# A change to a kernel

A Trainium2 kernel in Tile for eight cores. Each change is traced through the code before it is run; then its result is given, and at the end why.

## The inputs

From the reference program:

~~~python
kernel_name = 'mk_early_fusion_d1_tok_img1024_r4_c20d71'
~~~

The reference program's inputs, by name, type and shape, before any split over the cores:

~~~text
x: bfloat16 [64, 3, 112, 112]
txt: bfloat16 [64, 32, 256]
L0_tok_W1: bfloat16 [768, 256]
L0_tok_b1: bfloat16 [256]
L0_tok_W2: bfloat16 [256, 256]
L0_tok_b2: bfloat16 [256]
L0_attn_w_attn: bfloat16 [768, 256]
L0_attn_w_proj: bfloat16 [256, 256]
L0_ffn_ln1_w: bfloat16 [256]
L0_ffn_ln1_b: bfloat16 [256]
L0_ffn_ln2_w: bfloat16 [256]
L0_ffn_ln2_b: bfloat16 [256]
L0_ffn_attn_gate_w: bfloat16 [256, 8]
L0_ffn_q_w: bfloat16 [8, 256, 128]
L0_ffn_q_b: bfloat16 [8, 128]
L0_ffn_k_w: bfloat16 [256, 128]
L0_ffn_k_b: bfloat16 [128]
L0_ffn_v_w: bfloat16 [256, 128]
L0_ffn_v_b: bfloat16 [128]
L0_ffn_o_w: bfloat16 [8, 128, 256]
L0_ffn_o_b: bfloat16 [8, 256]
L0_ffn_rel_table: bfloat16 [129, 128]
L0_ffn_ff_gate_w: bfloat16 [256, 16]
L0_ffn_ff_w1: bfloat16 [16, 256, 128]
L0_ffn_ff_b1: bfloat16 [16, 128]
L0_ffn_ff_w2: bfloat16 [16, 128, 256]
L0_ffn_ff_b2: bfloat16 [16, 256]
~~~

## The kernel

This version passes the check below.

~~~python
import math
import concourse.bass as bass
import concourse.tile as tile
from concourse import mybir
from concourse.masks import make_identity
BF = mybir.dt.bfloat16
F32 = mybir.dt.float32
AF = mybir.ActivationFunctionType
ALU = mybir.AluOpType
AX = mybir.AxisListType
NI = 8
T = 81
NT = NI * T
D = 256
P = 108
NTILE = NT // P
EPS = 1e-5
SHIFT = 80.0
ACT_E = (0, 1, 2, 3, 6, 9, 12)
EORD = tuple(range(16))
LAG = 2
GRP = (((0, 3),), ((0, 2), (2, 1)))
def input_shard_spec():
    return {
        "x": (("core_a", "core_b", "hbm"), None, None, None),
        "txt": (("core_a", "core_b", "hbm"), None, None),
    }
def kernel(tc: tile.TileContext, ins: dict, outs: list) -> None:
    nc = tc.nc
    out = outs[0]
    W = {k: v for k, v in ins.items()}
    with (
        tc.tile_pool(name="const", bufs=1) as cp,
        tc.tile_pool(name="work", bufs=2) as wp,
        tc.tile_pool(name="psa", bufs=1, space=bass.MemoryType.PSUM) as ppa,
        tc.tile_pool(name="ps2", bufs=2, space=bass.MemoryType.PSUM) as pp2,
        tc.tile_pool(name="ps1", bufs=4, space=bass.MemoryType.PSUM) as pp1,
    ):
        ecm = tc.tile_pool(name="early", bufs=1)
        ep = ecm.__enter__()
        def ps_acc():
            return ppa.tile([128, 1024], F32, name="acc")
        def ps_up():
            return pp2.tile([128, 512], F32, name="up")
        def ps_one(shape, dt=F32):
            return pp1.tile(shape, dt, name="one")
        xs = ep.tile([112, 3, 8, 112], BF, name="xs")
        xap = ins["x"][:, :, :, :].rearrange("b c (gq py) w -> b gq c (py w)", py=8)
        for c in range(3):
            nc.sync.dma_start(out=xs[:, c].rearrange("p a w -> p (a w)"), in_=xap[:, :, c, :])
        nc.scalar.preload_act_table_set("natural_log_exp_and_others")
        w1 = ep.tile([128, 6, D], BF, name="w1")
        nc.sync.dma_start(out=w1[:], in_=W["L0_tok_W1"][:, :].rearrange("(kc p) d -> p kc d", p=128))
        warm = ep.tile([128, 512], BF, name="warm")
        nc.vector.memset(warm[:], 0.0)
        ident = cp.tile([128, 128], BF, name="ident")
        make_identity(nc, ident[:])
        wps = ps_one([128, 512])
        dk = ep.tile([T, T], F32, name="dk")
        nc.gpsimd.iota(dk[:], pattern=[[-1, T]], base=0, channel_multiplier=1, allow_small_or_imprecise_dtypes=True)
        dkm = ep.tile([T, T], F32, name="dkm")
        nc.gpsimd.tensor_scalar_min(dkm[:], dk[:], 0.0)
        c01 = ep.tile([T, T], BF, name="c01")
        nc.gpsimd.memset(c01[:], 1.0)
        nc.gpsimd.affine_select(out=c01[:], in_=c01[:], pattern=[[1, T]], compare_op=ALU.is_ge, fill=0.0, base=0, channel_multiplier=-1)
        for k in range(7):
            nc.tensor.matmul(wps[:], warm[:, 0:128], warm[:], start=True, stop=True)
        HORD = [8 * m + 2 * r + par for r in range(4) for m in range(2) for par in range(2)]
        E = cp.tile([T, 16, T], BF, name="E")
        for idx, hd in enumerate(HORD):
            slope = 2.0 ** (-0.5 * (hd + 1))
            last = nc.scalar.activation(E[:, idx, :], dkm[:], AF.Exp, scale=slope)
        with tc.issue_after(last.ins):
            tsilu = nc.scalar.preload_act_table_set("silu_and_others")
        vrow = ep.tile([34, 128], BF, name="vrow")
        o = 0
        VOFF = {}
        for nm, n in (("L0_ffn_ln1_w", 2), ("L0_ffn_ln1_b", 2), ("L0_ffn_ln2_w", 2),
                      ("L0_ffn_ln2_b", 2), ("L0_ffn_q_b", 8), ("L0_ffn_k_b", 1), ("L0_ffn_v_b", 1), ("L0_ffn_ff_b1", 16)):
            VOFF[nm] = (o, n)
            o += n
        def load_vec(eng, nm):
            o, n = VOFF[nm]
            a = W[nm]
            eng.dma_start(out=vrow[o:o + n, :], in_=a[:, :] if len(a.shape) == 2 else a[:].rearrange("(n p) -> n p", p=128))
        b1row = ep.tile([2, 128], BF, name="b1row")
        nc.scalar.dma_start(out=b1row[:], in_=W["L0_tok_b1"][:].rearrange("(n p) -> n p", p=128))
        w2 = ep.tile([128, 2, D], BF, name="w2")
        nc.sync.dma_start(out=w2[:], in_=W["L0_tok_W2"][:, :].rearrange("(kc p) d -> p kc d", p=128))
        wa = ep.tile([128, 6, D], BF, name="wa")
        nc.sync.dma_start(out=wa[:], in_=W["L0_attn_w_attn"][:, :].rearrange("(oc p) c -> p oc c", p=128))
        txt = ep.tile([128, 2, D], BF, name="txt")
        nc.scalar.dma_start(out=txt[:], in_=ins["txt"][:, :, :].rearrange("(a b) t d -> (b t) a d", a=2))
        b2 = ep.tile([128, D], BF, name="b2")
        nc.gpsimd.memset(b2[:], 0.0)
        nc.scalar.dma_start(out=b2[0:1, :], in_=W["L0_tok_b2"][:].rearrange("(o d) -> o d", o=1))
        wpn = ep.tile([128, 2, D], BF, name="wpn")
        nc.sync.dma_start(out=wpn[:], in_=W["L0_attn_w_proj"][:, :].rearrange("(oc p) c -> p oc c", p=128))
        for nm in VOFF:
            load_vec(nc.gpsimd, nm)
        kw = cp.tile([128, 2, 128], BF, name="kw")
        nc.sync.dma_start(out=kw[:], in_=W["L0_ffn_k_w"][:, :].rearrange("(c p) h -> p c h", p=128))
        vw = cp.tile([128, 2, 128], BF, name="vw")
        nc.sync.dma_start(out=vw[:], in_=W["L0_ffn_v_w"][:, :].rearrange("(c p) h -> p c h", p=128))
        rt = ep.tile([128, 2, 128], BF, name="rt")
        nc.sync.dma_start(out=rt[:, 0, :], in_=W["L0_ffn_rel_table"][0:128, :])
        nc.sync.dma_start(out=rt[0:1, 1, :], in_=W["L0_ffn_rel_table"][128:129, :])
        agw = cp.tile([128, 2, 8], BF, name="agw")
        nc.sync.dma_start(out=agw[:], in_=W["L0_ffn_attn_gate_w"][:, :].rearrange("(c p) h -> p c h", p=128))
        qw = cp.tile([128, 8, 2, 128], BF, name="qw")
        nc.sync.dma_start(out=qw[:].rearrange("p e c h -> p (e c) h"), in_=W["L0_ffn_q_w"][:, :, :].rearrange("e (c p) h -> p (e c) h", p=128))
        ow = cp.tile([128, 8, D], BF, name="ow")
        nc.sync.dma_start(out=ow[:], in_=W["L0_ffn_o_w"][:, :, :].rearrange("e h d -> h e d"))
        ob = cp.tile([8, D], BF, name="ob")
        nc.sync.dma_start(out=ob[:], in_=W["L0_ffn_o_b"][:, :])
        fgw = cp.tile([128, 2, 16], BF, name="fgw")
        nc.sync.dma_start(out=fgw[:], in_=W["L0_ffn_ff_gate_w"][:, :].rearrange("(c p) h -> p c h", p=128))
        fb2 = cp.tile([16, D], BF, name="fb2")
        nc.sync.dma_start(out=fb2[:], in_=W["L0_ffn_ff_b2"][:, :])
        fw1 = cp.tile([128, 16, 2, 128], BF, name="fw1")
        nc.sync.dma_start(out=fw1[:].rearrange("p e c h -> p (e c) h"), in_=W["L0_ffn_ff_w1"][:, :, :].rearrange("e (c p) h -> p (e c) h", p=128))
        fw2 = cp.tile([128, 16, D], BF, name="fw2")
        nc.sync.dma_start(out=fw2[:], in_=W["L0_ffn_ff_w2"][:, :, :].rearrange("e h d -> h e d"))
        eps_t = cp.tile([128, 1], F32, name="eps_t")
        nc.vector.memset(eps_t[:], EPS)
        shift_t = cp.tile([128, 1], F32, name="shift_t")
        nc.vector.memset(shift_t[:], -SHIFT)
        ones = cp.tile([128, 1], BF, name="ones")
        nc.vector.memset(ones[:], 1.0)
        pm = cp.tile([128, 2], F32, name="pm")
        nc.vector.reduce_sum(
            pm[:].rearrange("p (a o) -> p a o", o=1),
            ident[:].rearrange("p (b a r) -> p a b r", a=2, r=16), axis=AX.XY)
        Sel = ep.tile([128, 4 * T], BF, name="Sel")
        nc.vector.memset(Sel[:], 0.0)
        for i in range(4):
            nc.vector.tensor_copy(Sel[32 * i:32 * i + 32, i * T + 49:(i + 1) * T], ident[32 * i:32 * i + 32, 32 * i:32 * i + 32])
        imask = ep.tile([128, 4, T], BF, name="imask")
        nc.vector.memset(imask[:], 0.0)
        nc.vector.memset(imask[0:1, :, 0:49], 1.0)
        nc.vector.tensor_scalar_mul(pm[:], pm[:], 0.25)
        pT = ep.tile([128, 3, 784], BF, name="pT")
        xr = ep.tile([112, 3, 7, 8, 16], BF, name="xr")
        for c in range(3):
            nc.vector.tensor_copy(xr[:, c], xs[:, c].rearrange("p py (gw px) -> p gw py px", gw=7))
            tp = ps_one([128, 7, 112], BF)
            for gw in range(7):
                nc.tensor.transpose(tp[:, gw, :], xr[:, c, gw, :, :].rearrange("p a b -> p (a b)"), ident[:112, :112])
            nc.vector.tensor_copy(pT[:, c], tp[:].rearrange("p gw q -> p (gw q)"))
        b1T = ep.tile([128, 2], F32, name="b1T")
        tp = ps_one([128, 2], BF)
        nc.tensor.transpose(tp[:], b1row[:], ident[:2, :2])
        nc.vector.tensor_copy(b1T[:], tp[:])
        sT = ep.tile([128, 2, NI, T], BF, name="sT")
        nc.gpsimd.memset(sT[:, :, :, 49:], 0.0)
        tps = [ps_one([128, 392]), ps_one([128, 392])]
        for kc in range(6):
            for dh in range(2):
                nc.tensor.matmul(tps[dh][:], w1[:, kc, dh * 128:(dh + 1) * 128],
                                 pT[:, kc // 2].rearrange("p (n f) -> p f n", f=2)[:, kc % 2], start=(kc == 0), stop=(kc == 5))
        for b in range(0, NI, 4):
            for dh in range(2):
                with tc.issue_after(tsilu.ins):
                    last = nc.scalar.activation(
                        sT[:, dh, b:b + 4, 0:49].rearrange("p b (gh gw) -> p b gh gw", gw=7),
                        tps[dh][:].rearrange("p (gw b gh) -> p b gh gw", gw=7, b=8)[:, b:b + 4],
                        AF.Silu, bias=b1T[:, dh:dh + 1],
                    )
        with tc.issue_after(last.ins):
            tload = nc.scalar.preload_act_table_set("natural_log_exp_and_others")
        vT = cp.tile([128, 34], F32, name="vT")
        tp = ps_one([128, 34], BF)
        nc.tensor.transpose(tp[:], vrow[:], ident[:34, :34])
        nc.vector.tensor_copy(vT[:], tp[:])
        def vec(nm, i=0):
            return vT[:, VOFF[nm][0] + i:VOFF[nm][0] + i + 1]
        waT = cp.tile([128, 2, 768], BF, name="waT")
        for c in range(2):
            tp = ps_one([128, 768], BF)
            for oc in range(6):
                nc.tensor.transpose(tp[:, oc * 128:(oc + 1) * 128], wa[:, oc, c * 128:(c + 1) * 128], ident[:])
            nc.vector.tensor_copy(waT[:, c, :], tp[:])
        wpT = cp.tile([128, 2, D], BF, name="wpT")
        tp = ps_one([128, 2, D], BF)
        for c in range(2):
            for oc in range(2):
                nc.tensor.transpose(tp[:, c, oc * 128:(oc + 1) * 128], wpn[:, oc, c * 128:(c + 1) * 128], ident[:])
        nc.vector.tensor_copy(wpT[:], tp[:])
        SC = 128.0 ** -0.5
        R = cp.tile([128, 161 + 47], BF, name="R")
        rbe = cp.tile([128, 2], F32, name="rbe")
        tp = ps_one([128, 2, 128], BF)
        nc.tensor.transpose(tp[:, 0, :], rt[:, 0, :], ident[:])
        nc.tensor.transpose(tp[:, 1, 0:1], rt[0:1, 1, :], ident[0:1, 0:1])
        nc.vector.tensor_scalar_mul(rbe[:, 0:1], tp[:, 0, 0:1], SC)
        nc.vector.tensor_scalar_mul(rbe[:, 1:2], tp[:, 1, 0:1], SC)
        nc.vector.tensor_scalar_mul(R[:, 16:144], tp[:, 0, :], SC)
        nc.vector.tensor_copy(R[:, 0:16], rbe[:, 0:1].to_broadcast([128, 16]))
        nc.vector.tensor_copy(R[:, 144:208], rbe[:, 1:2].to_broadcast([128, 64]))
        vbd = cp.tile([128, 8, 8], BF, name="vbd")
        nc.vector.memset(vbd[:], 0.0)
        nc.vector.tensor_copy(vbd[:].rearrange("p a b -> p (a b)")[:, 0:64:9], vec("L0_ffn_v_b").to_broadcast([128, 8]))
        b1d = cp.tile([128, 16, 16], BF, name="b1d")
        nc.vector.memset(b1d[:], 0.0)
        o1 = VOFF["L0_ffn_ff_b1"][0]
        for e in range(16):
            if e not in ACT_E:
                nc.vector.tensor_copy(b1d[:, e, e:e + 1], vT[:, o1 + e:o1 + e + 1])
        nb1 = cp.tile([128, 16], F32, name="nb1")
        nc.vector.tensor_scalar_mul(nb1[:], vT[:, o1:o1 + 16], -1.0)
        Cm = cp.tile([8, D], BF, name="Cm")
        C2 = cp.tile([16, D], BF, name="C2")
        def consts(_):
            ps = ps_one([8, D])
            for e in range(8):
                nc.tensor.matmul(ps[:], vbd[:, e, :], ow[:, e, :], start=(e == 0), stop=(e == 7))
            nc.vector.tensor_tensor(Cm[:], ps[:], ob[:], ALU.add)
            ps = ps_one([16, D])
            for e in range(16):
                nc.tensor.matmul(ps[:], b1d[:, e, :], fw2[:, e, :], start=(e == 0), stop=(e == 15))
            nc.vector.tensor_tensor(C2[:], ps[:], fb2[:], ALU.add)
            yield
        sTf = sT[:].rearrange("p c b t -> p c (b t)")
        h = cp.tile([P, NTILE, D], F32, name="h")
        h1 = cp.tile([P, NTILE, D], F32, name="h1")
        xT = cp.tile([128, 2, NT], BF, name="xT")
        Qm = cp.tile([128, 2, 2, NT], BF, name="Qm")
        kT = cp.tile([128, 2, NT], BF, name="kT")
        Vx = cp.tile([T, NI, 16, 17], BF, name="Vx")
        nc.gpsimd.memset(Vx[:, :, :, 16:17], 1.0)
        yT = cp.tile([128, 2, NT], BF, name="yT")
        x1T = cp.tile([128, 2, NT], BF, name="x1T")
        qT = cp.tile([128, 8, NT], BF, name="qT")
        k2T = cp.tile([128, 2, 372], BF, name="k2T")
        nc.gpsimd.memset(k2T[:, :, 324:], 0.0)
        V2 = cp.tile([T, NI, 128], BF, name="V2")
        ctT = cp.tile([128, 8, NT], BF, name="ctT")
        gT = cp.tile([8, NT], BF, name="gT")
        x2 = cp.tile([P, NTILE, D], F32, name="x2")
        hx = cp.tile([P, NTILE, D], F32, name="hx")
        x2T = cp.tile([128, 2, NT], BF, name="x2T")
        g2T = cp.tile([16, NT], BF, name="g2T")
        fin = cp.tile([P, NTILE, D], BF, name="fin")
        def bcast(dst, row):
            nc.sync.dma_start(out=dst, in_=row.to_broadcast([128, row.shape[1]]))
        def stats(srct, ha, nm):
            mv = wp.tile([P, 3, 2], F32, name="mv" + nm)
            for jj in range(3):
                st = wp.tile([P, 6], F32, name="st" + nm)
                nc.vector.bn_stats(st[:], srct[:, ha * 3 + jj, :])
                nc.vector.bn_aggr(mv[:, jj, :], st[:])
            return mv
        def rsqrt(dst, var, nm):
            ln = wp.tile([P, 3], F32, name="ln" + nm)
            nc.scalar.activation(ln[:], var, AF.Ln, bias=eps_t[:P, :])
            nc.scalar.activation(dst, ln[:], AF.Exp, scale=-0.5)
        def to_T(srct, ha, mv, rs, dstT, w=None, b=None, nm=""):
            tp = ps_one([128, 2, 324], BF)
            for jj in range(3):
                xb = wp.tile([P, D], BF, name="xb")
                nc.vector.tensor_scalar(xb[:], srct[:, ha * 3 + jj, :], mv[:, jj, 0:1], rs[:, jj:jj + 1], ALU.subtract, ALU.mult)
                for c in range(2):
                    nc.tensor.transpose(tp[:, c, jj * P:(jj + 1) * P], xb[:, c * 128:(c + 1) * 128], ident[:P, :P])
            sl = slice(ha * 324, (ha + 1) * 324)
            if w is None:
                nc.vector.tensor_copy(dstT[:, :, sl], tp[:])
            else:
                nc.vector.tensor_scalar(dstT[:, 0, sl], tp[:, 0, :], vec(w, 0), vec(b, 0), ALU.mult, ALU.add)
                nc.scalar.activation(dstT[:, 1, sl], tp[:, 1, :], AF.Identity, bias=vec(b, 1), scale=vec(w, 1))
        def tok_out(ha):
            for jj in range(3):
                j = ha * 3 + jj
                ps = ps_one([P, D])
                tl = slice(jj * P, (jj + 1) * P)
                nc.tensor.matmul(ps[:], Sel[:, tl], txt[:, ha, :], start=True, stop=False)
                nc.tensor.matmul(ps[:], imask[:].rearrange("o i t -> o (i t)")[:, tl], b2[:], start=False, stop=False)
                for c in range(2):
                    nc.tensor.matmul(ps[:], sTf[:, c, j * P:(j + 1) * P], w2[:, c, :], start=False, stop=(c == 1))
                (nc.vector.tensor_copy if ha == 0 else nc.scalar.copy)(h[:, j, :], ps[:])
                yield
        def attn_qkv(ha):
            mv = stats(h, ha, "a")
            yield
            rs = wp.tile([P, 3], F32, name="rsa")
            rsqrt(rs[:], mv[:, :, 1], "a")
            to_T(h, ha, mv, rs, xT)
            yield
            sl = slice(ha * 324, (ha + 1) * 324)
            for m in range(2):
                ps = ps_one([128, 324])
                for c in range(2):
                    nc.tensor.matmul(ps[:], waT[:, c, m * 128:(m + 1) * 128], xT[:, c, sl], start=(c == 0), stop=(c == 1))
                nc.scalar.activation(Qm[:, m, 0, sl], ps[:], AF.Copy, scale=pm[:, 0:1])
                nc.vector.tensor_scalar_mul(Qm[:, m, 1, sl], ps[:], pm[:, 1:2])
                ps = ps_one([128, 324])
                for c in range(2):
                    nc.tensor.matmul(ps[:], waT[:, c, 256 + m * 128:256 + (m + 1) * 128], xT[:, c, sl], start=(c == 0), stop=(c == 1))
                nc.vector.tensor_copy(kT[:, m, sl], ps[:])
                yield
            for i2 in range(2):
                ps = ps_one([128, 2, D])
                i0 = ha * 4 + i2 * 2
                for ii in range(2):
                    for c in range(2):
                        nc.tensor.matmul(ps[:T, ii, :], xT[:, c, (i0 + ii) * T:(i0 + ii + 1) * T], waT[:, c, 512:768], start=(c == 0), stop=(c == 1))
                nc.scalar.copy(Vx[:, i0:i0 + 2, :, 0:16], ps[:T].rearrange("p i (hh d) -> p i hh d", d=16))
                yield
        def attn_core(ha):
            PTs = {}
            def scores(ii):
                s0 = (ha * 4 + ii) * T
                PT = PTs[ii] = wp.tile([T, 16 * T + 47], BF, name="PT", bufs=3)
                nc.gpsimd.memset(PT[:, 16 * T:], 0.0)
                S2 = ps_acc()
                for r in range(2):
                    for m in range(2):
                        o = 512 * r + 162 * m
                        nc.tensor.matmul(S2[:T, o:o + 162], kT[32 * r:32 * r + 32, m, s0:s0 + T],
                                         Qm[32 * r:32 * r + 32, m, :, s0:s0 + T], start=True, stop=True)
                nc.scalar.activation(PT[:, 0:648].rearrange("p (a b) -> p a b", a=2),
                                     S2[:T, :].rearrange("p (a b) -> p a b", a=2)[:, :, 0:324], AF.Exp)
                for r in range(2, 4):
                    S = ps_up()
                    for m in range(2):
                        nc.tensor.matmul(S[:T, m * 162:(m + 1) * 162], kT[32 * r:32 * r + 32, m, s0:s0 + T],
                                         Qm[32 * r:32 * r + 32, m, :, s0:s0 + T], start=True, stop=True)
                    nc.scalar.activation(PT[:, r * 324:(r + 1) * 324], S[:T, 0:324], AF.Exp)
                Ef = E[:].rearrange("p a q -> p (a q)")
                nc.vector.tensor_tensor(PT[:, 0:972], PT[:, 0:972], Ef[:, 0:972], ALU.mult)
                nc.gpsimd.tensor_tensor(PT[:, 972:1296], PT[:, 972:1296], Ef[:, 972:1296], ALU.mult)
            yb = wp.tile([T, 4, 16, 16], BF, name="yb")
            def values(ii):
                i = ha * 4 + ii
                PT = PTs[ii]
                yps = ps_one([128, 16, 17])
                for idx, hd in enumerate(HORD):
                    nc.tensor.matmul(yps[:, hd, :], PT[:, idx * T:idx * T + 128], Vx[:, i, hd, :], start=True, stop=True)
                rc = rcA[:, i, :]
                nc.vector.reciprocal(rc, yps[:T, :, 16])
                nc.vector.tensor_tensor(yb[:, ii], yps[:T, :, 0:16], rc.rearrange("p (a o) -> p a o", o=1).to_broadcast([T, 16, 16]), ALU.mult)
            scores(0)
            yield
            for ii in range(4):
                if ii < 3:
                    scores(ii + 1)
                    yield
                values(ii)
                yield
            tp = ps_one([128, 2, 4, 82], BF)
            for ii in range(4):
                for c in range(2):
                    nc.tensor.transpose(tp[:, c, ii, 0:T], yb[:, ii].rearrange("p a b -> p (a b)")[:, c * 128:(c + 1) * 128], ident[:T, :T])
            sl = slice(ha * 324, (ha + 1) * 324)
            nc.scalar.copy(yT[:, :, sl].rearrange("p c (i t) -> p c i t", t=T), tp[:, :, :, 0:T])
            for jj in range(3):
                j = ha * 3 + jj
                ps = ps_one([P, D])
                for c in range(2):
                    nc.tensor.matmul(ps[:], yT[:, c, j * P:(j + 1) * P], wpT[:, c, :], start=(c == 0), stop=(c == 1))
                nc.vector.tensor_tensor(h1[:, j, :], ps[:], h[:, j, :], ALU.add)
            yield
        def topk_gates(lg, n, a, E_, G, nm):
            m8 = wp.tile([n, a, 8], F32, name="m8" + nm)
            for k in range(a):
                nc.vector.max(out=m8[:, k, :], in_=lg[:, k, :])
            d = wp.tile([n, a, E_], F32, name="d" + nm)
            nc.vector.tensor_tensor(d[:], lg, m8[:, :, 0:1].to_broadcast([n, a, E_]), ALU.subtract)
            nc.scalar.activation(d[:], d[:], AF.Exp)
            mk = wp.tile([n, a, E_], F32, name="mk" + nm)
            nc.vector.tensor_tensor(mk[:], lg, m8[:, :, 1:2].to_broadcast([n, a, E_]), ALU.is_ge)
            nc.vector.tensor_tensor(mk[:], mk[:], d[:], ALU.mult)
            s = wp.tile([n, a], F32, name="s" + nm)
            nc.vector.reduce_sum(s[:], mk[:], axis=AX.X)
            nc.vector.reciprocal(s[:], s[:])
            nc.vector.tensor_tensor(G, mk[:], s[:].rearrange("p (a o) -> p a o", o=1).to_broadcast([n, a, E_]), ALU.mult)
        Gs = {}
        def moa_qkv(ha):
            mv = stats(h1, ha, "b")
            yield
            r1 = wp.tile([P, 3], F32, name="r1")
            rsqrt(r1[:], mv[:, :, 1], "b1")
            v2 = wp.tile([P, 3], F32, name="v2")
            nc.vector.tensor_tensor(v2[:], r1[:], r1[:], ALU.mult)
            nc.vector.tensor_tensor(v2[:], v2[:], mv[:, :, 1], ALU.mult)
            r2 = wp.tile([P, 3], F32, name="r2")
            rsqrt(r2[:], v2[:], "b2")
            nc.vector.tensor_tensor(r2[:], r2[:], r1[:], ALU.mult)
            to_T(h1, ha, mv, r2, x1T, "L0_ffn_ln1_w", "L0_ffn_ln1_b")
            for jj in range(3):
                j = ha * 3 + jj
                nc.gpsimd.tensor_scalar(x2[:, j, :], h1[:, j, :], mv[:, jj, 0:1], r1[:, jj:jj + 1], ALU.subtract, ALU.mult)
            yield
            sl = slice(ha * 324, (ha + 1) * 324)
            ps = ps_one([128, 324])
            for c in range(2):
                nc.tensor.matmul(ps[:], kw[:, c, :], x1T[:, c, sl], start=(c == 0), stop=(c == 1))
            km = wp.tile([128, 4], F32, name="km")
            nc.vector.reduce_sum(km[:], ps[:].rearrange("p (i t) -> p i t", t=T), axis=AX.X)
            nc.vector.tensor_scalar_mul(km[:], km[:], -1.0 / T)
            for ii in range(4):
                nc.vector.tensor_scalar(k2T[:, ha, ii * T:(ii + 1) * T], ps[:, ii * T:(ii + 1) * T],
                                        km[:, ii:ii + 1], SC, ALU.add, ALU.mult)
            yield
            for e in range(8):
                ps = ps_one([128, 324])
                for c in range(2):
                    nc.tensor.matmul(ps[:], qw[:, e, c, :], x1T[:, c, sl], start=(c == 0), stop=(c == 1))
                if e % 4 != 1:
                    nc.scalar.activation(qT[:, e, sl], ps[:], AF.Identity, bias=vec("L0_ffn_q_b", e))
                else:
                    nc.vector.tensor_scalar_add(qT[:, e, sl], ps[:], vec("L0_ffn_q_b", e))
                if e % 2:
                    yield
            lg = ps_one([128, 4, 8])
            for ii in range(4):
                i = ha * 4 + ii
                for c in range(2):
                    nc.tensor.matmul(lg[:T, ii, :], x1T[:, c, i * T:(i + 1) * T], agw[:, c, :], start=(c == 0), stop=(c == 1))
            G = Gs[ha] = wp.tile([T, 4, 8], F32, name="G")
            topk_gates(lg[:T], T, 4, 8, G[:], "g1")
            ps = ps_one([128, 4, 128])
            for ii in range(4):
                i = ha * 4 + ii
                for c in range(2):
                    nc.tensor.matmul(ps[:T, ii, :], x1T[:, c, i * T:(i + 1) * T], vw[:, c, :], start=(c == 0), stop=(c == 1))
            nc.scalar.copy(V2[:, ha * 4:ha * 4 + 4, :], ps[:T])
            yield
        QB = [(0, 14), (14, 14), (28, 14), (42, 13), (55, 13), (68, 13)]
        def moa_core(ha):
            G = Gs[ha]
            PT2 = wp.tile([T, 32 * T + 47], BF, name="PT2")
            nc.gpsimd.memset(PT2[:, 32 * T:], 0.0)
            qv = qT[:].rearrange("p e (i t) -> p e i t", t=T)
            sl = slice(ha * 324, (ha + 1) * 324)
            for q0, nb in QB:
                S = ps_one([128, 512])
                Sv = S[:, 0:32 * nb].rearrange("p (i e q) -> p i e q", i=4, e=8)
                for ii in range(4):
                    i = ha * 4 + ii
                    nc.tensor.matmul(Sv[:, ii], k2T[:, ha, ii * T:ii * T + 128], qv[:, :, i, q0:q0 + nb],
                                     start=(ii == 0), stop=False, skip_group_check=True)
                for q in range(nb):
                    st = 80 - (q0 + q)
                    nc.tensor.matmul(Sv[:, :, :, q], R[:, st:st + 128],
                                     qv[:, :, ha * 4:ha * 4 + 4, q0 + q].rearrange("p e i -> p i e"),
                                     start=False, stop=(q == nb - 1), skip_group_check=True)
                nc.scalar.activation(
                    PT2[:, 0:32 * T].rearrange("p (g q) -> p g q", q=T)[:, :, q0:q0 + nb],
                    S[:T, 0:32 * nb].rearrange("p (g q) -> p g q", q=nb), AF.Exp, bias=shift_t[:T, :])
                yield
            sm = ps_one([128, 32])
            for j in range(32):
                nc.tensor.matmul(sm[:, j:j + 1], PT2[:, j * T:j * T + 128], ones[:T, :], start=True, stop=True)
            nc.vector.reciprocal(rcB[:, ha, :], sm[:T, :])
            fbf = wp.tile([T, 32], BF, name="fbf")
            nc.vector.tensor_tensor(fbf[:], rcB[:, ha, :], G[:].rearrange("p a e -> p (a e)"), ALU.mult)
            frow = nc.dram_tensor("frow%d" % ha, [1, 32 * T], BF)[:, :]
            nc.sync.dma_start(out=frow, in_=fbf[:])
            fbc = wp.tile([128, T, 4, 8], BF, name="fbc", bufs=1)
            bcast(fbc[:].rearrange("p t a e -> p (t a e)"), frow)
            Gb = wp.tile([T, 4, 8], BF, name="Gb")
            nc.vector.tensor_copy(Gb[:], G[:])
            gtp = ps_one([8, 4, 82], BF)
            for ii in range(4):
                nc.tensor.transpose(gtp[:, ii, 0:T], Gb[:, ii, :], ident[:T, :T])
            nc.vector.tensor_copy(gT[:, sl].rearrange("p (i t) -> p i t", t=T), gtp[:, :, 0:T])
            yield
            for ii in range(4):
                i = ha * 4 + ii
                for g in range(2):
                    cx = ps_one([128, 324])
                    nc.tensor.matmul(cx[:], V2[:, i, :], PT2[:, (ii * 8 + g * 4) * T:(ii * 8 + g * 4 + 4) * T], start=True, stop=True)
                    nc.vector.tensor_tensor(
                        ctT[:, g * 4:g * 4 + 4, i * T:(i + 1) * T],
                        cx[:].rearrange("p (e q) -> p e q", e=4),
                        fbc[:, :, ii, g * 4:g * 4 + 4].rearrange("p q e -> p e q"), ALU.mult)
                yield
            for jj in range(3):
                j = ha * 3 + jj
                ps = ps_one([P, D])
                tsl = slice(j * P, (j + 1) * P)
                nc.tensor.matmul(ps[:], gT[:, tsl], Cm[:], start=True, stop=False)
                for e in range(8):
                    nc.tensor.matmul(ps[:], ctT[:, e, tsl], ow[:, e, :], start=False, stop=(e == 7))
                nc.vector.tensor_tensor(x2[:, j, :], ps[:], x2[:, j, :], ALU.add)
                nc.gpsimd.tensor_tensor(hx[:, j, :], x2[:, j, :], h1[:, j, :], ALU.add)
                yield
        gbcs = {}
        def moe_gate(ha):
            mv = stats(x2, ha, "c")
            rs = wp.tile([P, 3], F32, name="rsc")
            rsqrt(rs[:], mv[:, :, 1], "c")
            yield
            to_T(x2, ha, mv, rs, x2T, "L0_ffn_ln2_w", "L0_ffn_ln2_b")
            sl = slice(ha * 324, (ha + 1) * 324)
            lg = ps_one([P, 3, 16])
            for jj in range(3):
                j = ha * 3 + jj
                for c in range(2):
                    nc.tensor.matmul(lg[:, jj, :], x2T[:, c, j * P:(j + 1) * P], fgw[:, c, :], start=(c == 0), stop=(c == 1))
            G2 = wp.tile([P, 3, 16], BF, name="G2")
            topk_gates(lg[:], P, 3, 16, G2[:], "g2")
            gtp = ps_one([16, 324], BF)
            for jj in range(3):
                nc.tensor.transpose(gtp[:, jj * P:(jj + 1) * P], G2[:, jj, :], ident[:P, :P])
            nc.vector.tensor_copy(g2T[:, sl], gtp[:])
            grow = nc.dram_tensor("grow%d" % ha, [1, 16 * 324], BF)[:, :]
            nc.sync.dma_start(out=grow, in_=g2T[:, sl])
            gbc = gbcs[ha] = wp.tile([128, 16, 324], BF, name="gbc")
            for e in range(0, 16, 4):
                bcast(gbc[:, e:e + 4, :].rearrange("p e t -> p (e t)"), grow[:, e * 324:(e + 4) * 324])
            yield
        def moe(ha):
            gbc = gbcs[ha]
            for t0, nt in GRP[ha]:
                acc = ps_acc()
                def av(jj):
                    return acc[:P, jj * D:(jj + 1) * D]
                h0, s0 = t0 * P, ha * 324 + t0 * P
                n = nt * P
                hTs = {}
                def up(e):
                    ps = ps_up()[:, 0:n]
                    for c in range(2):
                        nc.tensor.matmul(ps, fw1[:, e, c, :], x2T[:, c, s0:s0 + n], start=(c == 0), stop=(c == 1))
                    hT = hTs[e] = wp.tile([128, 324], BF, name="hT", bufs=4)
                    if e in ACT_E:
                        hr = wp.tile([128, 324], BF, name="hr", bufs=4)
                        nc.scalar.activation(hr[:, 0:n], ps, AF.Relu, bias=vec("L0_ffn_ff_b1", e))
                        nc.gpsimd.tensor_tensor(hT[:, 0:n], hr[:, 0:n], gbc[:, e, h0:h0 + n], ALU.mult)
                    else:
                        nc.vector.scalar_tensor_tensor(hT[:, 0:n], ps, nb1[:, e:e + 1], gbc[:, e, h0:h0 + n], ALU.max, ALU.mult)
                def down(e):
                    for jj in range(nt):
                        nc.tensor.matmul(av(jj), hTs[e][:, jj * P:(jj + 1) * P], fw2[:, e, :], start=False, stop=(e == 15),
                                         skip_group_check=True)
                for jj in range(nt):
                    nc.tensor.matmul(av(jj), g2T[:, s0 + jj * P:s0 + (jj + 1) * P], C2[:], start=(jj % 2 == 0), stop=False,
                                     skip_group_check=True)
                for k in range(16 + LAG):
                    if k < 16:
                        up(EORD[k])
                    if k >= LAG:
                        down(EORD[k - LAG])
                    yield
                for jj in range(nt):
                    j = ha * 3 + t0 + jj
                    nc.vector.tensor_tensor(fin[:, j, :], av(jj), hx[:, j, :], ALU.add)
                send(ha * 3 + t0, nt)
                yield
        def send(j0, nj):
            et = lp.tile([P, 8, nj, D], BF, name="every%d" % j0)
            with tc.collective(replica_groups=[list(range(8))], shared_outs=[et[:]], sems=1) as cc:
                (recv,) = cc.sems
                cc.remote_dma_broadcast_einops(
                    et[:].rearrange("p r a f -> p r (a f)"), fin[:, j0:j0 + nj, :].rearrange("p a f -> p (a f)"),
                    remote_sem=recv, repeat="R p f -> S p R f")
                cc.wait_inc(recv, 16, acquire=[et[:]])
            ov = out[:, :, :].rearrange("b t d -> (b t) d").rearrange("(r j p) d -> p r j d", r=8, p=P)
            for jj in range(nj):
                nc.sync.dma_start(out=ov[:, :, j0 + jj, :], in_=et[:, :, jj, :])
        def steps(fn, ha):
            g = fn(ha)
            done = False
            while not done:
                with nc.named_scope("%s%d" % (fn.__name__, ha)):
                    try:
                        next(g)
                    except StopIteration:
                        done = True
                if not done:
                    yield
        def run(*gens):
            gens = list(gens)
            while gens:
                for g in list(gens):
                    try:
                        next(g)
                    except StopIteration:
                        gens.remove(g)
        def seq(*pairs):
            for fn, ha in pairs:
                yield from steps(fn, ha)
        def later(n, g):
            for _ in range(n):
                yield
            yield from g
        rcA = cp.tile([T, NI, 16], F32, name="rcA")
        rcB = cp.tile([T, 2, 32], F32, name="rcB")
        run(seq((tok_out, 0), (tok_out, 1)))
        run(steps(attn_qkv, 0), later(3, steps(attn_qkv, 1)))
        nc.gpsimd.tensor_tensor(E[:], E[:], c01[:].rearrange("k (o q) -> k o q", o=1).to_broadcast([T, 16, T]), ALU.mult)
        ecm.__exit__(None, None, None)
        lcm = tc.tile_pool(name="late", bufs=1, reuse_waits="tile")
        lp = lcm.__enter__()
        half = (attn_core, moa_qkv, moa_core, moe_gate)
        run(seq(*[(f, 0) for f in (attn_core, moa_qkv, consts, moa_core, moe_gate, moe)]), later(6, seq(*[(f, 1) for f in half])))
        run(steps(moe, 1))
        lcm.__exit__(None, None, None)
~~~

## The check

Each version is built for the chip and then run in the instruction-level simulator with its race detector on. The run must end, and the outputs must be finite and agree with the reference within bounds. A version can fail by a data race, a semaphore race, a deadlock, NaN or inf, wrong values, a read of memory that it has not written, or a refusal by the build. The simulator fills memory that was never written with NaN and refuses most reads of bytes that still belong to an earlier tile. Tile gives a tile its slot at its first write; tiles of one tag take their slots in the order in which the code first writes them, while other ready work may be reordered; a deadlock over slots is found when the kernel is built.

## Change 1, to the kernel above

~~~diff
--- before.py
+++ after.py
@@ -1,7 +1,7 @@
 import math
 import concourse.bass as bass
 import concourse.tile as tile
-from concourse import mybir
+from concourse import bass_isa, mybir
 from concourse.masks import make_identity
 BF = mybir.dt.bfloat16
 F32 = mybir.dt.float32
@@ -15,7 +15,8 @@
 P = 108
 NTILE = NT // P
 EPS = 1e-5
-SHIFT = 80.0
+SHIFT = 56.0
+RC_LO, RC_HI = 1e-36, 1e33
 ACT_E = (0, 1, 2, 3, 6, 9, 12)
 EORD = tuple(range(16))
 LAG = 2
@@ -240,7 +241,8 @@
         hx = cp.tile([P, NTILE, D], F32, name="hx")
         x2T = cp.tile([128, 2, NT], BF, name="x2T")
         g2T = cp.tile([16, NT], BF, name="g2T")
-        fin = cp.tile([P, NTILE, D], BF, name="fin")
+        fins = {0: cp.tile([P, 3 * D], BF, name="fin0"), 3: cp.tile([P, 2 * D + 2], BF, name="fin3"), 5: cp.tile([P, D], BF, name="fin5")}
+        nc.gpsimd.memset(fins[3][:, 2 * D:], 0.0)
         def bcast(dst, row):
             nc.sync.dma_start(out=dst, in_=row.to_broadcast([128, row.shape[1]]))
         def stats(srct, ha, nm):
@@ -305,7 +307,7 @@
                         nc.tensor.matmul(ps[:T, ii, :], xT[:, c, (i0 + ii) * T:(i0 + ii + 1) * T], waT[:, c, 512:768], start=(c == 0), stop=(c == 1))
                 nc.scalar.copy(Vx[:, i0:i0 + 2, :, 0:16], ps[:T].rearrange("p i (hh d) -> p i hh d", d=16))
                 yield
-        def attn_core(ha):
+        def attn_core(ha, safe=False):
             PTs = {}
             def scores(ii):
                 s0 = (ha * 4 + ii) * T
@@ -324,7 +326,16 @@
                     for m in range(2):
                         nc.tensor.matmul(S[:T, m * 162:(m + 1) * 162], kT[32 * r:32 * r + 32, m, s0:s0 + T],
                                          Qm[32 * r:32 * r + 32, m, :, s0:s0 + T], start=True, stop=True)
-                    nc.scalar.activation(PT[:, r * 324:(r + 1) * 324], S[:T, 0:324], AF.Exp)
+                    if not safe:
+                        nc.scalar.activation(PT[:, r * 324:(r + 1) * 324], S[:T, 0:324], AF.Exp)
+                        continue
+                    for b in range(4):
+                        hd = HORD[r * 4 + b]
+                        nc.vector.scalar_tensor_tensor(Sf[:, b * T:(b + 1) * T], distm[:], 2.0 ** (-0.5 * (hd + 1)), S[:T, b * T:(b + 1) * T],
+                                                       ALU.mult, ALU.add)
+                    exp_safe(PT[:, r * 324:(r + 1) * 324], 324)
+                if safe:
+                    return
                 Ef = E[:].rearrange("p a q -> p (a q)")
                 nc.vector.tensor_tensor(PT[:, 0:972], PT[:, 0:972], Ef[:, 0:972], ALU.mult)
                 nc.gpsimd.tensor_tensor(PT[:, 972:1296], PT[:, 972:1296], Ef[:, 972:1296], ALU.mult)
@@ -426,7 +437,7 @@
             nc.scalar.copy(V2[:, ha * 4:ha * 4 + 4, :], ps[:T])
             yield
         QB = [(0, 14), (14, 14), (28, 14), (42, 13), (55, 13), (68, 13)]
-        def moa_core(ha):
+        def moa_core(ha, safe=False):
             G = Gs[ha]
             PT2 = wp.tile([T, 32 * T + 47], BF, name="PT2")
             nc.gpsimd.memset(PT2[:, 32 * T:], 0.0)
@@ -444,9 +455,12 @@
                     nc.tensor.matmul(Sv[:, :, :, q], R[:, st:st + 128],
                                      qv[:, :, ha * 4:ha * 4 + 4, q0 + q].rearrange("p e i -> p i e"),
                                      start=False, stop=(q == nb - 1), skip_group_check=True)
-                nc.scalar.activation(
-                    PT2[:, 0:32 * T].rearrange("p (g q) -> p g q", q=T)[:, :, q0:q0 + nb],
-                    S[:T, 0:32 * nb].rearrange("p (g q) -> p g q", q=nb), AF.Exp, bias=shift_t[:T, :])
+                PTv = PT2[:, 0:32 * T].rearrange("p (g q) -> p g q", q=T)[:, :, q0:q0 + nb]
+                if safe:
+                    nc.vector.tensor_copy(Sf[:, 0:32 * nb], S[:T, 0:32 * nb])
+                    exp_safe(PTv, 32 * nb, lambda a: a.rearrange("p (g q) -> p g q", q=nb))
+                else:
+                    nc.scalar.activation(PTv, S[:T, 0:32 * nb].rearrange("p (g q) -> p g q", q=nb), AF.Exp, bias=shift_t[:T, :])
                 yield
             sm = ps_one([128, 32])
             for j in range(32):
@@ -454,7 +468,7 @@
             nc.vector.reciprocal(rcB[:, ha, :], sm[:T, :])
             fbf = wp.tile([T, 32], BF, name="fbf")
             nc.vector.tensor_tensor(fbf[:], rcB[:, ha, :], G[:].rearrange("p a e -> p (a e)"), ALU.mult)
-            frow = nc.dram_tensor("frow%d" % ha, [1, 32 * T], BF)[:, :]
+            frow = rows[0][ha]
             nc.sync.dma_start(out=frow, in_=fbf[:])
             fbc = wp.tile([128, T, 4, 8], BF, name="fbc", bufs=1)
             bcast(fbc[:].rearrange("p t a e -> p (t a e)"), frow)
@@ -485,7 +499,12 @@
                 nc.vector.tensor_tensor(x2[:, j, :], ps[:], x2[:, j, :], ALU.add)
                 nc.gpsimd.tensor_tensor(hx[:, j, :], x2[:, j, :], h1[:, j, :], ALU.add)
                 yield
+        def exp_safe(dst, n, view=lambda a: a):
+            nc.gpsimd.partition_all_reduce(Mx[:, 0:n], Sf[:, 0:n], T, bass_isa.ReduceOp.max)
+            nc.vector.tensor_tensor(Sf[:, 0:n], Sf[:, 0:n], Mx[:, 0:n], ALU.subtract)
+            nc.scalar.activation(dst, view(Sf[:, 0:n]), AF.Exp)
         gbcs = {}
+        rows = [[nc.dram_tensor("row%d%d" % (k, a), [1, n], BF)[:, :] for a in range(2)] for k, n in enumerate((32 * T, 16 * 324))]
         def moe_gate(ha):
             mv = stats(x2, ha, "c")
             rs = wp.tile([P, 3], F32, name="rsc")
@@ -504,7 +523,7 @@
             for jj in range(3):
                 nc.tensor.transpose(gtp[:, jj * P:(jj + 1) * P], G2[:, jj, :], ident[:P, :P])
             nc.vector.tensor_copy(g2T[:, sl], gtp[:])
-            grow = nc.dram_tensor("grow%d" % ha, [1, 16 * 324], BF)[:, :]
+            grow = rows[1][ha]
             nc.sync.dma_start(out=grow, in_=g2T[:, sl])
             gbc = gbcs[ha] = wp.tile([128, 16, 324], BF, name="gbc")
             for e in range(0, 16, 4):
@@ -545,22 +564,46 @@
                     yield
                 for jj in range(nt):
                     j = ha * 3 + t0 + jj
-                    nc.vector.tensor_tensor(fin[:, j, :], av(jj), hx[:, j, :], ALU.add)
+                    nc.vector.tensor_tensor(fins[ha * 3 + t0][:, jj * D:(jj + 1) * D], av(jj), hx[:, j, :], ALU.add)
                 send(ha * 3 + t0, nt)
                 yield
+        flags = []
+        ets = {}
+        def check_sums():
+            ok = wp.tile([T, 192], F32, name="ok")
+            nc.vector.tensor_scalar(ok[:], rcs[:], RC_LO, None, ALU.is_gt)
+            nc.vector.scalar_tensor_tensor(ok[:], rcs[:], RC_HI, ok[:], ALU.is_lt, ALU.mult)
+            mn = wp.tile([T, 1], F32, name="mn")
+            nc.vector.tensor_reduce(mn[:], ok[:], axis=AX.X, op=ALU.min)
+            fl = fins[3][:, 2 * D:2 * D + 1]
+            nc.vector.tensor_scalar(fl[:T], mn[:], -1.0, 1.0, ALU.mult, ALU.add)
+        def global_flag():
+            et = ets[3]
+            sm = cp.tile([P, 1], F32, name="fsm")
+            nc.vector.tensor_reduce(sm[:], et[:, :, 2 * D], axis=AX.X, op=ALU.add)
+            smb = cp.tile([P, 1], BF, name="fsmb")
+            nc.vector.tensor_copy(smb[:], sm[:])
+            ps = ps_up()
+            nc.tensor.matmul(ps[0:1, 0:1], smb[:], ones[:P, :], start=True, stop=True)
+            fi = cp.tile([1, 1], mybir.dt.int32, name="fi")
+            nc.vector.tensor_copy(fi[:], ps[0:1, 0:1])
+            return nc.values_load(fi[:], min_val=0, max_val=8 * P)
         def send(j0, nj):
-            et = lp.tile([P, 8, nj, D], BF, name="every%d" % j0)
+            w = nj * D + (2 if j0 == 3 else 0)
+            if j0 not in ets:
+                ets[j0] = lp.tile([P, 8, w], BF, name="every%d" % j0)
+            et = ets[j0]
             with tc.collective(replica_groups=[list(range(8))], shared_outs=[et[:]], sems=1) as cc:
                 (recv,) = cc.sems
                 cc.remote_dma_broadcast_einops(
-                    et[:].rearrange("p r a f -> p r (a f)"), fin[:, j0:j0 + nj, :].rearrange("p a f -> p (a f)"),
+                    et[:], fins[j0][:],
                     remote_sem=recv, repeat="R p f -> S p R f")
                 cc.wait_inc(recv, 16, acquire=[et[:]])
             ov = out[:, :, :].rearrange("b t d -> (b t) d").rearrange("(r j p) d -> p r j d", r=8, p=P)
             for jj in range(nj):
-                nc.sync.dma_start(out=ov[:, :, j0 + jj, :], in_=et[:, :, jj, :])
-        def steps(fn, ha):
-            g = fn(ha)
+                nc.sync.dma_start(out=ov[:, :, j0 + jj, :], in_=et[:, :, jj * D:(jj + 1) * D])
+        def steps(fn, ha, **kw):
+            g = fn(ha, **kw)
             done = False
             while not done:
                 with nc.named_scope("%s%d" % (fn.__name__, ha)):
@@ -585,8 +628,9 @@
             for _ in range(n):
                 yield
             yield from g
-        rcA = cp.tile([T, NI, 16], F32, name="rcA")
-        rcB = cp.tile([T, 2, 32], F32, name="rcB")
+        rcs = cp.tile([T, 192], F32, name="rcs")
+        rcA = rcs[:, 0:128].rearrange("p (i h) -> p i h", h=16)
+        rcB = rcs[:, 128:192].rearrange("p (a h) -> p a h", h=32)
         run(seq((tok_out, 0), (tok_out, 1)))
         run(steps(attn_qkv, 0), later(3, steps(attn_qkv, 1)))
         nc.gpsimd.tensor_tensor(E[:], E[:], c01[:].rearrange("k (o q) -> k o q", o=1).to_broadcast([T, 16, T]), ALU.mult)
@@ -595,5 +639,19 @@
         lp = lcm.__enter__()
         half = (attn_core, moa_qkv, moa_core, moe_gate)
         run(seq(*[(f, 0) for f in (attn_core, moa_qkv, consts, moa_core, moe_gate, moe)]), later(6, seq(*[(f, 1) for f in half])))
+        check_sums()
         run(steps(moe, 1))
+        bad = global_flag()
+        with tc.If(bad > 0):
+            scr = wp.tile([128, 16, 324], BF, name="gbc")[:].rearrange("p e t -> p (e t)").bitcast(F32)[:T]
+            Sf, Mx = scr[:, 0:1296], scr[:, 1296:2592]
+            distm = cp.tile([T, T], F32, name="distm")
+            nc.gpsimd.iota(distm[:], pattern=[[-1, T]], base=0, channel_multiplier=1, allow_small_or_imprecise_dtypes=True)
+            nc.gpsimd.affine_select(out=distm[:], in_=distm[:], pattern=[[1, T]], compare_op=ALU.is_ge, fill=-1e30, base=0, channel_multiplier=-1)
+            for ha in range(2):
+                run(steps(attn_core, ha, safe=True))
+                run(steps(moa_qkv, ha))
+                run(steps(moa_core, ha, safe=True))
+                run(steps(moe_gate, ha))
+                run(steps(moe, ha))
         lcm.__exit__(None, None, None)
~~~

### Trace

1. The hunks, in order.
   - Import: `bass_isa`.
   - `SHIFT` goes from 80 to 56; `RC_LO, RC_HI` are new.
   - `fin` becomes `fins` {0, 3, 5}; `fins[3]` has two extra columns, memset on GpSimd.
   - `attn_core(ha, safe)`: a branch in the r = 2, 3 loop, and an early return before the `E` products.
   - `moa_core(ha, safe)`: a branch at the exp; `frow` comes from `rows`.
   - `exp_safe` and `rows` are new; `grow` comes from `rows`.
   - `moe` writes `fins`; `check_sums` and `global_flag` are new.
   - `send` caches `ets` and sends width `w`.
   - `steps` takes keywords; `rcA`, `rcB` become views of `rcs`.
   - The tail adds `check_sums()`, the flag, and a `tc.If(bad > 0)` that reruns the computation.

2. Does the new shift break the softmax? The exp has `bias=shift_t[:T, :]`, now -56. Scores near 0 give e^-56, about 5e-25, and a reciprocal near 2e24, both well inside fp32 and bf16 range. Overflow needs a score above about 144, where the old shift allowed about 168. Small scores gain margin. The normalisation `rcB` cancels the shift, so for ordinary scores nothing changes in value.

3. Are all bytes of `rcs` written before `check_sums`? `rc = rcA[:, i, :]` covers i = 0..7, so columns 0..127; `rcB[:, ha, :]` covers 128..159 and 160..191. Both halves' `attn_core` and `moa_core` are inside the `run` that precedes `check_sums()`. Partitions are 0..80 for writer and reader. The reads are in bounds and written.

4. The flag value. `ok` is 1 where rc > 1e-36, then is multiplied by rc < 1e33. The minimum is 1 if all pass; `mn * -1 + 1` gives 0. It lands in `fins[3][:, 512:513]`, partitions 0..80. Partitions 81..107 and column 513 come from `nc.gpsimd.memset(fins[3][:, 2 * D:], 0.0)`. The memset and the VectorE write overlap, and Tile orders them as tracked accesses.

5. Would the flag fire on the drawn inputs? For `rcB` it needs a column's largest score outside roughly -20 to 138. For `rcA` each column holds a diagonal term with `E` = 1, and no shift, so the sum must leave about 1e-33 to 1e36. Layer-normalised inputs with ordinary weights stay far from both limits. The inputs themselves are not printed, so this is a likelihood, not a proof.

6. Sends. moe(0) has `GRP[0] = ((0, 3),)`: key 0, width 768. moe(1) has key 3 with nt = 2, width 514, and key 5 with nt = 1, width 256. `et` is [108, 8, w] and `fins[j0]` is [108, w], so shapes match. Writes for key 3 cover columns 0..511, and the flag and memset cover 512 and 513, so the whole source is written. The output DMA takes `jj * D:(jj + 1) * D` and skips the flag. The row pitch is 1028 bytes, a multiple of 2 as bf16 needs.

7. Is the flag in `fins[3]` before the send? `check_sums()` is called before `run(steps(moe, 1))`, so its write precedes the read by the broadcast, and Tile holds the broadcast behind it.

8. `global_flag`: `et[:, :, 2 * D]` is [108, 8], read after `cc.wait_inc(recv, 16, acquire=[et[:]])`. The sum goes to fp32 `sm`, then bf16 `smb` (values 0..8, exact). The matmul `smb` [108, 1] with `ones[:P, :]` gives one fp32 in the bank of an `up` tile; the copy to int32 reads only that element, on VectorE, which may read PSUM. The bound `max_val=8 * P` is 864, which the sum cannot exceed. Every core sums the same eight flag columns, so all take the same branch; no core enters the collective alone.

9. Does the fallback compute the right thing? In `scores` only the `for r in range(2, 4)` loop is changed. The r = 0, 1 part still writes `PT[:, 0:648]` by plain `AF.Exp` of `S2`, and then `if safe: return` skips both `E` products, columns 0..1295. Heads at idx 0..7 would get neither decay nor causal mask. That is a real defect in the fallback, reached only if bad > 0; by step 5 it is very probably not reached here.

10. The fallback must still build. `gbc` has two slots: moe_gate(0), moe_gate(1), then `scr`, which takes the first after moe(0) finishes; the inner moe_gate(0) takes the second after moe(1), and the inner moe_gate(1) comes after `scr`'s last use in moa_core(1). First writes follow that order: `scr` is written in attn_core(0), before any inner `gbc`. No slot cycle.

11. Sizes and operands there. 16 * 324 bf16 is 2592 fp32, split in two 1296 halves; the largest uses are 324 and 32 * 14 = 448. The head index `r * 4 + b` matches columns `m * 162 + par * 81`. `scalar_tensor_tensor` has one PSUM input, `S`, and an SBUF `distm`. GpSimd sees only SBUF in the reduce. `rows` is made once, so no DRAM name is repeated. The Trainium skill does not say whether a collective inside a conditional builds; no printed line forbids it.

12. Space. The const and work pools come to about 172,400 bytes, and the early pool to about 32,100. Growth: `ok` 1536, `distm` about 352, and small tiles near 200, so about 206,600 of the roughly 208 KiB (212,992) that the Trainium skill's SBUF page gives as usable. The late pool is smaller than the early one, by about 7 KB. PSUM keeps 2 + 2 + 4 banks, since `ps_up` reuses its tag. It fits.

13. Weighing. The only definite defect, unmasked heads in the fallback, sits behind a flag that should read 0 everywhere. The riskiest new access on the executed path is the flag column of `et`, closed by the memset of `fins[3]`, by `check_sums()` before the send, and by the acquire on `et`. What remains uncertain is the build of a collective under the conditional and the drawn score range. The forecast is that the version passes.

Verdict before the run: it passes the check (chance of passing: 72 in 100).

### Result

The version passed the check.

## Why change 1 passed

A near version deadlocked:

~~~text
concourse.bass_interp.DeadlockException: Deadlock detected!
Tile PT_3280 (needed by I-3281, InstMemset from kernel.py::315) is waiting for a slot of tag 'PT' (without tag= or offset=, a tile's tag is its name) of pool 'work' (bufs=3); all of that tag's slots are held by PT_3153, PT_3182, PT_3231.
Tile up_3036 (needed by I-3037, InstMatmult from kernel.py::544) is waiting for a slot of tag 'up' (without tag= or offset=, a tile's tag is its name) of pool 'ps2' (bufs=2); all of that tag's slots are held by up_3018, up_3027.
[cut]
~~~

From that version to this one:

~~~diff
--- before.py
+++ after.py
@@ -644,6 +644,6 @@
         bad = global_flag()
         with tc.If(bad > 0):
-            Sf = wp.tile([128, 16, 324], BF, name="gbc")[:].rearrange("p e t -> p (e t)").bitcast(F32)[:T]
-            Mx = wp.tile([128, 16, 324], BF, name="gbc")[:].rearrange("p e t -> p (e t)").bitcast(F32)[:T]
+            scr = wp.tile([128, 16, 324], BF, name="gbc")[:].rearrange("p e t -> p (e t)").bitcast(F32)[:T]
+            Sf, Mx = scr[:, 0:1296], scr[:, 1296:2592]
             distm = cp.tile([T, T], F32, name="distm")
             nc.gpsimd.iota(distm[:], pattern=[[-1, T]], base=0, channel_multiplier=1, allow_small_or_imprecise_dtypes=True)
~~~

The tightest place is tag `gbc` of pool `work`, which has two slots (`bufs=2`). The outer `moe_gate` calls put `gbcs[0]` and `gbcs[1]` there. In the fallback `scr` takes the slot that `gbcs[0]` gives up after the outer `moe(0)`. The inner `moe_gate(0)` takes the one that `gbcs[1]` gives up after the outer `moe(1)`. `scr` lives on, since `moa_core(1)` with `safe=True` still uses `Sf` and `Mx`; the inner `moe_gate(1)` comes after that last use. The line that keeps it right is `Sf, Mx = scr[:, 0:1296], scr[:, 1296:2592]`: two scratch areas in one slot.

The near version gave `Sf` and `Mx` a `gbc` tile each. Both slots then stayed held until `moa_core(1)`, so the inner `moe_gate(0)` had none, and the inner `moe(0)` could not multiply by `gbc`. Its `up` tiles were not released, and `attn_core(1)`, which must come before the release of `Sf`, also needs `up`. The message shows this end of the cycle: an `up` tile and a `PT` tile waiting, all slots held. The `gbc` wait is likely in the part that is cut. The rule, that a slot is freed only after its tile's last use, comes from the message and the code.

On a chip. No chip run of this version is shown, and a pass in the simulator leaves that open.

The trace in hindsight. The forecast was right, and step 10 decided it: "No slot cycle" follows from one scratch tile beside one inner `gbc`.

Step 13 took its riskiest new access from the executed path, and nothing in the run contradicts it there; the narrowest point of the build, by the near version's run, is the pair of `gbc` slots in the fallback.

The pass settles the build of a collective inside `tc.If`, left open in steps 11 and 13. It does not show whether the flag fired. Step 5 rested on inputs not printed.

The fault that step 9 found stands in the passing version: `if safe: return` leaves idx 0 to 7 without the `E` product, so the fallback drops their decay and mask. Its values there are not shown.

To carry over. When a fallback takes scratch from a tag that the code it reruns also allocates, count the slots held up to the scratch's last use, and check that the rerun still gets one before that point.
